# A change to a kernel

A Trainium2 kernel in raw Bass. Each change is traced through the code before it is run; then its result is given, and at the end why.

## The inputs

From the reference program:

~~~python
kernel_name = 'mk_hybrid_d2_jaxref_r8_6a40ac'
~~~

The reference program's inputs, by name, type and shape:

~~~text
L0_attn_a_x: float32 [1, 2048, 128]
L0_attn_a_W_r: float32 [128, 128]
L0_attn_a_W_k: float32 [128, 128]
L0_attn_a_W_v: float32 [128, 128]
L0_attn_a_W_w: float32 [128, 128]
L0_attn_a_W_o: float32 [128, 128]
L0_attn_a_u: float32 [16, 8]
L0_attn_a_tm_r: float32 [128]
L0_attn_a_tm_k: float32 [128]
L0_attn_a_tm_v: float32 [128]
L0_attn_a_tm_w: float32 [128]
L0_attn_a_ln_w: float32 [8]
L0_attn_a_ln_b: float32 [8]
L0_attn_b_W_qkv: float32 [384, 128]
L0_attn_b_W_out: float32 [128, 128]
L0_ffn_Wg: float32 [128, 8]
L0_ffn_bg: float32 [8]
L0_ffn_W1: float32 [8, 128, 256]
L0_ffn_b1: float32 [8, 256]
L0_ffn_W2: float32 [8, 256, 128]
L0_ffn_b2: float32 [8, 128]
L1_attn_a_W_q: float32 [128, 128]
L1_attn_a_W_k: float32 [128, 128]
L1_attn_a_W_v: float32 [128, 128]
L1_attn_a_b_q: float32 [128]
L1_attn_a_b_k: float32 [128]
L1_attn_a_b_v: float32 [128]
L1_attn_b_wq: float32 [128, 1024]
L1_attn_b_wk_down: float32 [128, 64]
L1_attn_b_wv_down: float32 [128, 64]
L1_attn_b_wk_up: float32 [32, 128]
L1_attn_b_wv_up: float32 [32, 128]
L1_attn_b_wo: float32 [1024, 128]
L1_ffn_W1: float32 [128, 512]
L1_ffn_b1: float32 [512]
L1_ffn_W2: float32 [512, 128]
L1_ffn_b2: float32 [128]
L1_ffn_ln_gamma: float32 [128]
L1_ffn_ln_beta: float32 [128]
L1_ffn_Wr: float32 [128, 8]
L1_ffn_br: float32 [8]
~~~

## The kernel

This version passes the check below. Parts that the changes do not touch are left out, as marked.

~~~python
from contextlib import ExitStack
import numpy as np
import concourse.bass as bass
from concourse import mybir
F32 = mybir.dt.float32
BF16 = mybir.dt.bfloat16
I32 = mybir.dt.int32
ALU = mybir.AluOpType
ACT = mybir.ActivationFunctionType
AX = mybir.AxisListType
RADD = bass.bass_isa.ReduceOp.add
P = 128
T = 2048
NT = T // P
CH = 512
NC = T // CH
TPC = CH // P
MASKED = -1.0e30
LOWEST = -3.0e38
class Stage:
    next_ln = None
    tiles_ahead = 0
    def sync(self, sp):
        pass
    def gpsimd(self, g):
        pass
    def tensor(self, pe):
        pass
    def scalar(self, s):
        pass
    def vector(self, v):
        pass
# ... lines 33 to 36 left out
class Chain:
    def __init__(self, eng, sem, base=0):
        self.eng, self.sem, self.base, self.n = eng, sem, base, 0
    def mark(self, ins):
        self.n += 1
        return ins.then_inc(self.sem, 1)
    def wait(self):
        self.eng.wait_ge(self.sem, self.base + self.n)
    def __call__(self, ins):
        self.mark(ins)
        self.wait()
class Kernel:
    def __init__(self, nc, ctx, dram):
        self.nc, self.ctx, self.d = nc, ctx, dram
        self.n_sem = 0
        sb = self.sb
        self.X = sb("X", [P, NT, P])
        self.H = sb("H", [P, NT, P])
        self.HT = sb("HT", [P, 1 + T])
        self.cst = sb("cst", [P, CST_COLS])
        self.gates = sb("gates", [P, NT, 8])
        self.experts_mem = ExpertsMemory(self)
        self.causal_mem = CausalMemory(self)
        self.router_mem = RouterMemory(self)
        self.ident = self.cst[:, 0:P]
# ... lines 62 to 67 stand in the diff
        self.identb = sb("identb", [P, P], BF16)
        self.onesb = sb("onesb", [P, P], BF16)
        self.zerosb = sb("zerosb", [P, 2], BF16)
        self.eps = sb("eps", [P, 1])
        self.PS = ctx.enter_context(nc.psum_tensor("PS", [P, 8, CH], F32))
    def sb(self, name, shape, dt=F32, ctx=None):
        return (ctx or self.ctx).enter_context(self.nc.sbuf_tensor("sb_" + name, shape, dt))
    def sem(self, name):
        self.n_sem += 1
# ... lines 77 to 83 stand in the diff
        self.mv = k.sb("mv", [P, NT, 2])
        self.sd = k.sb("sd", [P, NT])
        self.rstd = k.sb("rstd", [P, NT])
        self.uses = 0
        self.moments = k.sem("ln_moments")
        self.deviation = k.sem("ln_deviation")
        self.normed = k.sem("ln_normed")
        self.turned = k.sem("ln_turned")
        self.ready = k.sem("ln_ready")
        self.steps = k.sem("ln_steps")
class ExpertsMemory:
    def __init__(self, k):
        self.hid = [k.sem(f"hid{b}") for b in range(4)]
        self.hid_used = [k.sem(f"hid_used{b}") for b in range(4)]
        self.out = [k.sem(f"expert{b}") for b in range(2)]
        self.out_used = [k.sem(f"expert_used{b}") for b in range(2)]
        self.ready = k.sem("experts_ready")
        self.hid_count = self.out_count = self.ready_count = 0
class CausalMemory:
    def __init__(self, k):
        self.first = [k.sem(f"first{h}") for h in range(2)]
        self.filled = k.sem("filled")
        self.constants = k.sem("constants")
        self.vproj = k.sem("vproj")
        self.values = k.sem("values")
        self.rests = k.sem("rests")
        self.rounded = k.sem("rounded")
        self.uses = self.first_count = self.constant_count = self.rest_count = self.rounded_count = 0
class RouterMemory:
    def __init__(self, k):
        self.logits = k.sem("logits")
        self.read = k.sem("logits_read")
        self.shifted = k.sem("logits_shifted")
        self.exps = k.sem("router_exps")
        self.steps = k.sem("router_steps")
        self.uses = self.step_count = 0
        self.p = k.sb("rt_p", [P, NT, 8])
        self.a = k.sb("rt_a", [P, NT, 1])
        self.left = k.sb("rt_left", [P, NT, 8])
        self.sel = k.sb("rt_sel", [P, 2, NT, 8])
class LayerNorm(Stage):
    def __init__(self, k, src, dst, dst_t, src_ready, gamma=None, beta=None, banks=(0, 1, 2, 3)):
        self.k, self.src, self.dst, self.dst_t = k, src, dst, dst_t
        self.src_ready, self.gamma, self.beta, self.banks = src_ready, gamma, beta, banks
        self.mem = k.ln_mem
        self.use = self.mem.uses
        self.mem.uses += 1
        self.ready = self.mem.ready
        self.ahead = 0
    def statistics(self, v, n, tiles):
        for i in range(tiles):
            v.bn_stats(self.mem.stats[:, bass.ds(n + i, 1), :], self.src[:, bass.ds(n + i, 1), :]) \
                .then_inc(self.mem.steps, 1)
    def chunk_ready(self, c):
        return self.use * NC + c + 1
    @property
    def all_ready(self):
        return self.use * NC + NC
    def vector(self, v):
        m, first = self.mem, self.use * (NT + 1)
# ... lines 144 to 159 left out
    def tensor(self, pe):
        for c in range(NC):
            if self.banks[c] in self.banks[:c]:
                pe.wait_ge(self.ready, self.chunk_ready(c - 2))
            pe.wait_ge(self.mem.normed, self.chunk_ready(c))
            for i in range(TPC):
                ins = pe.transpose(self.k.PS[:, self.banks[c], i * P:(i + 1) * P], self.dst[:, c * TPC + i, :],
                                   self.k.ident)
            ins.then_inc(self.mem.turned, 1)
    def scalar(self, s):
# ... lines 170 to 172 left out
        for c in range(NC):
            s.wait_ge(m.turned, self.chunk_ready(c))
            out = self.dst_t[:, 1 + c * CH:1 + (c + 1) * CH]
            if self.gamma is None:
                s.activation(out, self.k.bank(self.banks[c]), ACT.Copy).then_inc(m.ready, 1)
            else:
                s.activation(out, self.k.bank(self.banks[c]), ACT.Identity, bias=self.beta,
                             scale=self.gamma).then_inc(m.ready, 1)
class Setup(Stage):
    STEPS = 13
    def __init__(self, k):
        self.k = k
        sb = k.sb
# ... lines 186 to 190 left out
        self.steps = k.sem("setup_steps")
        self.ready = k.sem("setup_ready")
        self.zeroed = k.sem("setup_zeroed")
# ... lines 194 to 210 left out
        k.woutT = sb("woutT", [P, 4, P])
        k.bv = sb("bv", [P, P])
# ... lines 213 to 218 stand in the diff
        sb = lambda n, sh, dt=F32: self.k.sb(n, sh, dt, ctx)
        self.k.wT = sb("wT", [P, 5, P])
        self.k.wvrep = sb("wvrep", [P, 8, P])
        self.rows = sb("rows", [32, P])
# ... lines 223 to 276 left out
    def sync(self, sp):
        sp.dma_start(self.k.X[:, :, :], self.k.d["L0_attn_a_x"][0].rearrange("(n p) d -> p n d", p=P)) \
            .then_inc(self.loaded_x, 16)
        early, rest = self.loads()
        for dst, src in early:
            sp.dma_start(dst, src).then_inc(self.loaded, 16)
        for dst, src in rest:
            sp.dma_start(dst, src).then_inc(self.loaded_rest, 16)
    def gpsimd(self, g):
        k = self.k
        g.memset(k.eps[:, :], 1e-5).then_inc(self.zeroed, 1)
        g.memset(k.onesb[:, :], 1.0).then_inc(self.zeroed, 1)
        g.memset(k.zerosb[:, :], 0.0).then_inc(self.zeroed, 1)
        g.memset(self.wpad[:, :, :, :], 0.0).then_inc(self.zeroed, 1)
        g.memset(k.HT[:, 0:1], 0.0).then_inc(self.zeroed, 1)
    def tensor(self, pe):
        k = self.k
        pe.wait_ge(self.loaded, self.n_loaded)
        for i in range(4):
            ins = pe.transpose(k.PS[:, 4, i * P:(i + 1) * P], self.wraw[:, i, :], k.ident)
        ins.then_inc(self.turned[0], 1)
        pe.transpose(k.PS[:, 5, 0:P], self.wraw[:, 4, :], k.ident)
        pe.transpose(k.PS[:, 5, P:P + 32], self.rows[:, :], k.cst[0:32, 0:32]).then_inc(self.turned[1], 1)
    def scalar(self, s):
        s.wait_ge(self.zeroed, self.n_zeroed)
    def copies(self, v):
        k, ch = self.k, Chain(v, self.steps)
# ... lines 304 to 316 left out
        v.sem_inc(self.ready, 1)
class SetupCopies(Stage):
    def __init__(self, k):
        self.k = k
    def vector(self, v):
        self.k.setup.copies(v)
class LaterWeights(Stage):
    def __init__(self, k):
        self.k, self.setup = k, k.setup
        self.turned = self.setup.turned
        self.copied = [k.sem(f"later_copied{i}") for i in range(2)]
        self.ready = k.sem("later_ready")
# ... lines 329 to 334 left out
    def gpsimd(self, g):
        k, s = self.k, self.setup
        g.wait_ge(s.loaded_rest, s.n_rest)
        g.wait_ge(s.loaded, s.n_loaded)
        g.wait_ge(s.zeroed, s.n_zeroed)
        g.tensor_copy(s.wpad[:, :, :, 0:8], s.wraw[:, 8, :].rearrange("p (g j d) -> p g j d", g=4, j=4)) \
            .then_inc(self.ready, 1)
# ... lines 342 to 352 stand in the diff
                pe.wait_ge(self.copied[n % 2], n // 2)
            for i, a in enumerate(ins_):
# ... lines 355 to 371 left out
    def scalar(self, act):
        k, s = self.k, self.setup
        n = 0
        for _, out in self.groups():
# ... lines 376 to 381 left out
        act.activation(s.wkupT[:, :], k.PS[:, 4, 0:32], ACT.Copy).then_inc(self.copied[0], 1)
        act.activation(s.wvupT[:, :], k.PS[:, 4, 32:64], ACT.Copy).then_inc(self.copied[0], 1)
# ... lines 384 to 389 left out
    def vector(self, v):
        k, s, ch = self.k, self.setup, Chain(v, self.setup.steps, self.setup.STEPS)
        v.wait_ge(s.loaded_rest, s.n_rest)
        split_rows(ch, v, s.row0[:, :, :], s.rowr[:, :, :], s.rowb[:, :, :], k.seed0[:, :, :], k)
        v.wait_ge(self.copied[0], 1)
        for i in range(2):
            for a in range(2):
                ch(v.tensor_copy(k.wqkvT[:, 3 + i, :].rearrange("p (m a) -> p m a", a=2)[:, :, a:a + 1],
                                 k.wqkvT[:, i, :].rearrange("p (m a) -> p m a", a=2)[:, :, 1 - a:2 - a]))
# ... lines 399 to 408 left out
class Perturb:
    def __init__(self, k):
        self.k = k
        sb = k.sb
        self.steps = k.sem("perturb_steps")
        self.ready = k.sem("perturb_ready")
# ... lines 415 to 434 left out
        ch = Chain(g, self.steps)
# ... lines 436 to 476 left out
        ch = Chain(g, self.steps)
# ... lines 478 to 500 left out
        ch = Chain(v, self.rows_split)
# ... lines 502 to 504 left out
    def __init__(self, perturb):
        self.perturb = perturb
    def gpsimd(self, g):
        self.perturb.gpsimd(g)
        g.wait_ge(self.perturb.ready, 16)
    def vector(self, v):
        self.perturb.split_b2(v)
class Rwkv(Stage):
    STEPS0, STEPS = 4, 7
    tiles_ahead = NT - TPC
    def __init__(self, k, ht, ln):
        self.k, self.ht, self.ln = k, ht, ln
        s = lambda n: k.sem("rwkv_" + n)
        self.mixed = s("mixed")
        self.projected = s("projected")
# ... lines 520 to 537 left out
        self.ready = s("ready")
        self.steps = s("steps")
        self.zeroed = s("zeroed")
    def alloc(self, ctx):
        sb = lambda n, sh: self.k.sb("rw_" + n, sh, ctx=ctx)
# ... lines 543 to 631 left out
        ch = Chain(v, self.steps, (NC - 1) * self.STEPS + self.STEPS0)
# ... lines 633 to 670 left out
    def gpsimd(self, g):
        def turn(c):
            for j in range(8):
                b = j % 2
                g.wait_ge(self.taken, c * 5 + 2)
                g.wait_ge(self.vrep_used[b], c * 4 + j // 2 + 1)
                g.wait_ge(self.kv_used[b], c * 4 + j // 2)
                g.tensor_tensor(self.kvj[:, b, :], self.kk[:, :], self.vj[:, b, :], ALU.mult).then_inc(self.kv[b], 1)
        each(g, NC, turn)
# ... lines 680 to 730 left out
    tiles_ahead = NT - TPC
    def __init__(self, k, name, ht, ln, router, w1, w2, b1, seed, func, experts, tiles,
                 needs=(), between=()):
        self.k, self.name, self.ht, self.ln, self.router = k, name, ht, ln, router
# ... lines 735 to 738 left out
        self.hid, self.hid_used, self.out, self.out_used, self.ready = m.hid, m.hid_used, m.out, m.out_used, m.ready
# ... lines 740 to 743 left out
    def alloc(self, ctx):
        self.g = self.k.sb(self.name + "_hidden", [P, 2, self.M, CH], ctx=ctx)
    def tensor(self, pe):
        k, E, M = self.k, self.E, self.M
        uses = E * M // 4
# ... lines 749 to 751 left out
        for sem, val in self.needs:
# ... lines 753 to 788 left out
        uses = E * M // 4
        for sem, val in self.needs:
# ... lines 791 to 828 left out
    def x_ready(self, c):
        return [(self.ready, self.ready0 + c + 1)]
class Router(Stage):
    def __init__(self, k, name, ht, ln, w, bias, top2):
        self.k, self.ht, self.ln, self.w, self.bias, self.top2 = k, ht, ln, w, bias, top2
        m = k.router_mem
        self.logits, self.shifted, self.exps, self.steps, self.read = m.logits, m.shifted, m.exps, m.steps, m.read
        self.nth, self.step0 = m.uses + 1, m.step_count
        m.uses += 1
        m.step_count += 22 if top2 else 6
    def tensor(self, pe):
        k = self.k
        pe.wait_ge(self.ln.ready, self.ln.all_ready)
        for n in range(NT):
            ins = pe.matmul(k.PS[:, 7, n * 8:(n + 1) * 8], self.ht[:, 1 + n * P:1 + (n + 1) * P], self.w,
                            start=True, stop=True)
        ins.then_inc(self.logits, 1)
    def scalar(self, s):
        m = self.k.router_mem
        s.wait_ge(self.shifted, self.nth)
        s.activation(m.p[:, :, :], m.p[:, :, :], ACT.Exp, scale=0.2 if self.top2 else 1.0).then_inc(self.exps, 1)
# ... lines 850 to 852 left out
        k, m, ch = self.k, self.k.router_mem, Chain(v, self.steps, self.step0)
# ... lines 854 to 889 left out
class CausalHeads(Stage):
    tiles_ahead = NT - TPC
    R = 3
    AHEAD = 3
    def __init__(self, k, name, ln, quads, sources, blocks, rows, kheads, value_w, vheads, vdim, scale, wout,
                 scratch, rotate, summed, rate):
        self.k, self.name, self.ln, self.NQ = k, name, ln, quads
        self.sources, self.blocks, self.rows, self.kheads = sources, blocks, rows, kheads
        self.value_w, self.vheads, self.vdim, self.scale = value_w, vheads, vdim, scale
        self.wout, self.scratch, self.rotate, self.summed = wout, scratch, rotate, summed
        self.rate = rate
        self.NP = 1 + max(b[0] for b in blocks[0])
        s = lambda n: k.sem(name + "_" + n)
        if rotate:
            self.table = s("table")
        self.projected = s("projected")
        self.split = s("split")
        self.stored = [s(f"stored{i}") for i in range(len(sources))]
        self.steps = s("steps")
        m, ns = k.causal_mem, len(sources)
        self.first, self.filled, self.constants = m.first, m.filled, m.constants
        self.vproj, self.values, self.rests, self.rounded = m.vproj, m.values, m.rests, m.rounded
# ... lines 912 to 926 left out
        self.ring_full = [s(f"ring_full{b}") for b in range(self.R)]
        self.ring_free = [s(f"ring_free{b}") for b in range(self.R)]
        self.maxima = s("maxima")
        self.max_rows = [s(f"max_rows{b}") for b in range(2)]
        self.scores = [s(f"scores{p}") for p in range(2)]
        self.exps = [s(f"exps{p}") for p in range(2)]
        self.weighted = s("weighted")
        self.moved = s("moved")
        self.normed = s("normed")
        self.ready = s("ready")
        self.units = [(c, kj) for c in range(NC) for kj in range((c + 1) * TPC)]
        self.plan = self.make_plan()
    def alloc(self, ctx):
        sb = lambda n, sh, dt=F32: self.k.sb(self.name + "_" + n, sh, dt, ctx)
        self.Q = sb("Q", [P, 2, 4, self.NP, T], BF16)
        self.K = sb("K", [P, 2, self.kheads, self.NP, T], BF16)
        self.vcols = self.vdim + (0 if self.summed else 1)
        self.V = sb("V", [P, NT, self.vheads, self.vcols])
        self.acc = sb("acc", [P, 4, CH]) if self.summed else None
        self.mp = sb("mp", [P, 2, NC, 4, TPC])
        self.neg = sb("neg", [P, 2, 4, TPC])
        self.negp = sb("negp", [P, 2, 4, 3, TPC], BF16)
        self.negT = sb("negT", [3 * 4 * TPC, 2, P], BF16)
        self.O = sb("O", [P, 2, CH])
        self.On = sb("On", [P, 2, CH])
        self.rec = sb("rec", [P, CH])
        self.sums = None if self.summed else sb("sums", [P, 4 * CH // P])
# ... lines 954 to 962 left out
    def chunk_maxima(self, g, c):
        items = []
        for i in range(TPC):
            for kc in range(c + 1):
                share = 1 if kc < c else TPC // (i + 1)
                items += [("max", g, c, i, kc, tuple(range(j, j + share))) for j in range(0, 4, share)]
        return items
    def make_plan(self):
        n = len(self.units)
        total = self.NQ * n
        items, due = [], []
# ... lines 974 to 977 left out
        def wanted(u):
            late = max(min(d, np.ceil(d - self.rate * max(0, first - self.AHEAD - u))) for first, d in due)
            steady = (due[-1][1] - start) * u / (due[-1][0] - self.AHEAD)
            return int(min(len(items), max(late, start + steady)))
        start = 0
        start = wanted(0)
        steps = [[] for _ in range(total + 7)]
        turn_at = dict((d, (i // NC, i % NC)) for i, (u, d) in enumerate(due))
        up_front, pending = [], []
        done = 0
# ... lines 988 to 998 left out
        relays = []
# ... lines 1000 to 1010 left out
        plan = [(None, it) for it in up_front]
        for u, mine in enumerate(steps):
# ... lines 1013 to 1027 left out
    def unit(self, u):
        g, i = divmod(u, len(self.units))
        c, kj = self.units[i]
        q0 = max(0, kj - c * TPC) * P
        return g, c, kj, q0
# ... lines 1033 to 1056 left out
        ring = 0
        for u, item in self.plan:
# ... lines 1059 to 1070 left out
        k, kind = self.k, item[0]
# ... lines 1072 to 1106 left out
        _, g, c = item
# ... lines 1108 to 1118 left out
        g, c, kj, q0 = self.unit(u)
# ... lines 1120 to 1137 left out
        g, c, kj, q0 = self.unit(u)
        n = self.chunk(g, c)
        last = (c + 1) * TPC - 1
# ... lines 1141 to 1178 left out
        total = self.NQ * len(self.units)
# ... lines 1180 to 1208 left out
    def gpsimd(self, g):
        if not self.summed:
            return
        for u in range(self.NQ * len(self.units)):
            self.add_weights(g, u, 0, slice(0, 3))
    def add_weights(self, eng, u, who, heads):
        quad, c, kj, q0 = self.unit(u)
# ... lines 1216 to 1223 left out
        new, acc = self.PT[:, u % 2, heads, q0:CH], self.acc[:, heads, q0:CH]
# ... lines 1225 to 1233 left out
        k, ch, ns = self.k, Chain(v, self.steps), len(self.sources)
# ... lines 1235 to 1265 left out
        ring = 0
        for u, item in self.plan:
# ... lines 1268 to 1285 left out
    def dve_item(self, v, ch, item, bank, ring):
        k, kind = self.k, item[0]
        b, uses = self.ring_bank(ring)
        free = self.ring_free[b]
        if kind == "max":
# ... lines 1291 to 1296 left out
            if (i, kc, heads[-1]) == (TPC - 1, c, 3):
# ... lines 1298 to 1302 left out
                ch(v.tensor_reduce(neg, self.mp[:, n % 2, 0:c + 1, :, :].rearrange("p k j i -> p j i k"), AX.X, ALU.max,
                                   negate=True))
# ... lines 1305 to 1310 left out
        elif kind == "turn":
            _, g, c = item
# ... lines 1313 to 1316 left out
        elif kind == "sum":
            _, g, c = item
# ... lines 1319 to 1331 left out
        else:
            _, g, c = item
            xc = k.X[:, c * TPC:(c + 1) * TPC, :]
# ... lines 1335 to 1340 left out
    def x_ready(self, c):
        return [(self.ready, c + 1)]
# ... lines 1343 to 1361 left out
    def sync(self, sp):
        ns = len(self.sources)
        heads, rows = self.shape
        sp.wait_ge(self.ln.mem.moments, self.ln.use + 1)
        if self.rotate:
            sp.dma_start(self.tab[:, :, :], self.k.d["rotation"]).then_inc(self.table, 16)
        for c in range(NC):
            cols = slice(c * CH, (c + 1) * CH)
            for i, (w, partner) in enumerate(self.sources):
                sp.wait_ge(self.split, c * ns + i + 1)
                for part in range(3):
                    d = rows // 3
                    sp.dma_start(self.scratch[i, :, part * d:(part + 1) * d, cols],
                                 self.parts[:, i, part, :]).then_inc(self.stored[i], 16)
        for sem in self.stored:
            sp.wait_ge(sem, 16 * self.split_dmas * NC)
        sp.wait_ge(self.constants, self.constants0 + self.n_constants)
        self.load_stacks(sp, 1, slice(0, T), self.stacked[1])
        for u, item in self.plan:
            if item[0] == "turn":
                _, g, c = item
                if c == NC - 1 and 2 <= g + 1 < self.NQ:
                    sp.wait_ge(self.weighted, g * len(self.units))
                    self.load_stacks(sp, g + 1, slice(0, T), self.stacked[(g + 1) % 2])
                n = self.chunk(g, c)
                b, uses = self.ring_bank(self.turned_at(g, c))
                sp.wait_ge(self.ring_free[b], uses + 1)
                for j in range(4):
                    sp.dma_start(self.Q[self.rows:self.rows + 3, g % 2, j, 0, c * CH:(c + 1) * CH],
                                 self.negT[3 * TPC * j:3 * TPC * (j + 1), n % 2, :]).then_inc(self.max_rows[n % 2], 16)
            elif item[0] in ("sums", "reciprocals"):
                n = self.chunk(*item[1:])
                rows = self.O[self.vdim::32, n % 2, :]
                if item[0] == "sums":
                    sp.wait_ge(self.moved, n + 1)
                    sp.dma_start(self.sums[:, :], rows).then_inc(self.sums_in, 16)
# ... lines 1398 to 1403 stand in the diff
        self.k, self.name, self.ln = k, name, ln
        s = lambda n: k.sem(name + "_" + n)
        self.projected = s("projected")
        self.q_ready = s("q_ready")
        self.k_ready = s("k_ready")
        self.vproj = s("vproj")
        self.values = s("values")
        self.tile = s("tile")
        self.scores = s("scores")
        self.maxima = s("maxima")
        self.exps = s("exps")
        self.turned = s("turned")
        self.moved = s("moved")
        self.weighted = s("weighted")
        self.added = s("added")
        self.steps = s("steps")
        self.scale = float(P ** -0.5)
    def alloc(self, ctx):
        sb = lambda n, sh, dt=F32: self.k.sb(self.name + "_" + n, sh, dt, ctx)
# ... lines 1423 to 1428 left out
        self.neg = sb("neg", [P, 2])
        self.sum = sb("sum", [P, 2])
        self.rec = sb("rec", [P, 2])
    def tensor(self, pe):
        k = self.k
        pe.wait_ge(self.ln.ready, self.ln.all_ready)
        def turn(c):
# ... lines 1436 to 1452 left out
        def scores(i, b):
# ... lines 1454 to 1477 left out
        def turn(t):
# ... lines 1479 to 1486 left out
    def scalar(self, s):
        k = self.k
        def turn(c):
# ... lines 1490 to 1496 left out
        def exps(i, b):
# ... lines 1498 to 1512 left out
        def turn(t):
# ... lines 1514 to 1523 left out
    def vector(self, v):
        k = self.k
        def turn(c):
# ... lines 1527 to 1536 left out
        def maxima(i, b, first=0):
            v.wait_ge(self.scores, i + 1)
            v.tensor_reduce(self.neg[:, b:b + 1], k.PS[:, 0:NC, :].rearrange("p c n -> p (c n)"), AX.X, ALU.max,
                            negate=True).then_inc(self.steps, 1)
# ... lines 1541 to 1543 left out
        def add(i, b, later=True):
# ... lines 1545 to 1551 left out
            v.scalar_tensor_tensor(xi, k.PS[:, 6 + b, 0:P], self.rec[:, b:b + 1], xi, ALU.mult, ALU.add) \
                .then_inc(self.added, 1)
        maxima(0, 0, first=1)
        def turn(t, later):
# ... lines 1556 to 1565 left out
        if self.next_ln:
            v.wait_ge(self.added, i)
            self.next_ln.statistics(v, i - 1, 1)
        v.wait_ge(self.weighted, i + 1)
        v.reciprocal(self.rec[:, 1:2], self.sum[:, 1:2]).then_inc(self.steps, 1)
        v.wait_ge(self.steps, 2 * NT)
        v.scalar_tensor_tensor(k.X[:, i, :], k.PS[:, 7, 0:P], self.rec[:, 1:2], k.X[:, i, :], ALU.mult, ALU.add) \
            .then_inc(self.added, 1)
    def x_ready(self, c):
        return [(self.added, (c + 1) * TPC)]
CST_ORDER = N_CST * P
CST_COLS = N_CST * P + 8
def constants():
# ... lines 1579 to 1581 left out
    same = (r[:, None] // 8 == r[None, :] // 8).astype(np.float32)
    c[:, P:2 * P] = same
    c[:, 2 * P:3 * P] = same / 8
    c[:, 3 * P:4 * P] = (r[:, None] // 32 == r[None, :] // 32) & (r[:, None] % 32 == 8)
    c[:, 4 * P:5 * P] = 1.0
    for j in range(8):
# ... lines 1588 to 1593 stand in the diff
    freqs = (np.float32(1.0) / np.float32(10000.0) ** (np.arange(0, 8, 2, dtype=np.float32) / np.float32(8))) \
        .astype(np.float32)
    ang = np.outer(freqs, np.arange(T, dtype=np.float32)).astype(np.float32)
    p = np.arange(P)
    a = ang[(p % 8) // 2]
    sign = np.where(p % 2 == 0, -1.0, 1.0).astype(np.float32)[:, None]
# ... lines 1600 to 1607 left out
def build(nc, d, upto=8, start=0):
    with ExitStack() as ctx:
# ... lines 1610 to 1613 left out
        x_ready = lambda c: [(k.setup.loaded_x, 16)]
        def norm():
            ln = LayerNorm(k, k.X, k.H, k.HT, x_ready)
# ... lines 1617 to 1622 left out
        def experts0(name):
            ln = norm()
# ... lines 1625 to 1631 left out
        def rope_attention():
            ln = norm()
# ... lines 1634 to 1642 left out
        def rwkv():
            stages.append(k.setup)
            ln = norm()
# ... lines 1646 to 1655 left out
        def full_attention():
            ln = norm()
# ... lines 1658 to 1662 left out
        def experts1(name, first):
            with ExitStack() as arena:
                ln = norm()
# ... lines 1666 to 1672 left out
                e = Experts(k, name, k.HT, ln, r, lambda e, m: k.w1[:, e, m * P:(m + 1) * P],
                            lambda e, m: k.w1b[:, e, m, :], lambda e, m: k.b1[:, e, m:m + 1], k.seed1,
                            ACT.Gelu_apprx_tanh, 2, 4, needs=[(perturb.rows_split, 8), (perturb.ready, 16)],
                            between=[inner, r])
                e.alloc(arena)
            stages.append(e)
# ... lines 1679 to 1689 stand in the diff
            return a.x_ready
        makers = [rwkv, lambda: experts0("moe1"), rope_attention, lambda: experts0("moe2"), full_attention,
                  lambda: experts1("ffn1", True), latent_attention, lambda: experts1("ffn2", int(start) == 7)]
        for make in makers[start:int(upto)]:
            x_ready = make()
# ... lines 1695 to 1698 left out
        def _(sp):
            for s in stages:
                s.sync(sp)
            for c in range(NC):
                for sem, val in x_ready(c):
                    sp.wait_ge(sem, val)
                sp.dma_start(out[:, c * TPC:(c + 1) * TPC, :], k.X[:, c * TPC:(c + 1) * TPC, :]) \
                    .then_inc(stored, 16)
            sp.wait_ge(stored, 16 * NC)
        @block.gpsimd
        def _(g):
# ... lines 1710 to 1712 left out
        def _(pe):
# ... lines 1714 to 1716 left out
        def _(act):
# ... lines 1718 to 1720 left out
        def _(v):
            for s in stages:
                s.vector(v)
# ... lines 1724 to 1730 stand in the diff
    nc = bacc.Bacc("TRN2", target_bir_lowering=False, num_devices=1)
    arrays = {f"in_{n}": np.ascontiguousarray(inputs[n]) for n in INPUTS}
    arrays["in_const"] = constants()
    arrays["in_rotation"] = rotation()
    d = {n[3:]: nc.dram_tensor(n, a.shape, F32, kind="ExternalInput").ap() for n, a in arrays.items()}
    d["out"] = nc.dram_tensor("out", (1, T, P), F32, kind="ExternalOutput").ap()
# ... lines 1737 to 1740 left out
~~~

## The check

Each version is built for the chip and then run in the instruction-level simulator with its race detector on. The run must end, and the outputs must be finite and agree with the reference within bounds. A version can fail by a data race, a semaphore race, a deadlock, NaN or inf, wrong values, a read of memory that it has not written, or a refusal by the build. The simulator fills memory that was never written with NaN and refuses most reads of bytes that still belong to an earlier tile. The race detector takes semaphore waits and drains, with what follows from them, as order. Queue order serves between TensorE's matmuls and transposes, except in the row-tile case below; on another engine it does not order a compute instruction's write after an earlier compute instruction's read, whatever the distance. It also counts as data races, when nothing orders them, two engines on one PSUM bank and 32-partition quadrant, reads included; two matmuls from different row tiles of one tiling mode into one bank and quadrant; and two Pool instructions in which different Q7 cores both read or both write the same 16 partitions, the cores being counted from each operand's start partition. A wait on an engine's compute instruction covers its earlier compute instructions. Most reads of SBUF or PSUM bytes last written under another tensor's name are refused, padding included.

## Change 1, to the kernel above

~~~diff
--- before.py
+++ after.py
@@ -62,6 +62,7 @@
         self.group_sum = self.cst[:, P:2 * P]
         self.group_mean = self.cst[:, 2 * P:3 * P]
         self.den_rope = self.cst[:, 3 * P:4 * P]
+        self.den_strip = self.cst[:, 15 * P:16 * P]
         self.ones_col = self.cst[:, 4 * P:4 * P + 32]
         self.mask_qk = sb("mask_qk", [P, P], BF16)
         self.mask_kq = sb("mask_kq", [P, P], BF16)
@@ -77,7 +78,7 @@
         return self.ctx.enter_context(self.nc.semaphore(name))
     def bank(self, b, cols=CH):
         return self.PS[:, b, 0:cols]
-N_CST = 5 + 8 + 2
+N_CST = 5 + 8 + 2 + 1
 class NormMemory:
     def __init__(self, k):
         self.stats = k.sb("stats", [P, NT, 6])
@@ -213,6 +214,7 @@
         k.w3 = sb("w3", [P, 3, P])
         k.wkv = sb("wkv", [P, 2, 64])
         k.wc = sb("wc", [P, 8, 32])
+        k.wkrep = sb("wkrep", [P, 2, 4, 32])
         k.wy = sb("wy", [P, 2, P])
         self.n_zeroed = 5
     def alloc(self, ctx):
@@ -342,11 +344,14 @@
         g.tensor_copy(k.identb[:, :], k.ident).then_inc(self.ready, 1)
         g.tensor_copy(k.mask_qk[:, :], k.cst[:, (5 + 8) * P:(6 + 8) * P]).then_inc(self.ready, 1)
         g.tensor_copy(k.mask_kq[:, :], k.cst[:, (6 + 8) * P:(7 + 8) * P]).then_inc(self.ready, 1)
+        for i in range(2):
+            g.tensor_copy(k.wkrep[:, i, :, :], k.wkv[:, 0, 32 * i:32 * i + 32].rearrange("p (a l) -> p a l", a=1)
+                          .broadcast_to([P, 4, 32])).then_inc(self.ready, 1)
     def tensor(self, pe):
         k, s = self.k, self.setup
         pe.wait_ge(s.loaded_rest, s.n_rest)
         pe.wait_ge(s.ready, 1)
-        pe.wait_ge(self.ready, 4)
+        pe.wait_ge(self.ready, 6)
         n = 0
         for ins_, _ in self.groups():
             if n >= 2:
@@ -1398,6 +1403,417 @@
                 else:
                     sp.wait_ge(self.inverted, n + 1)
                     sp.dma_start(rows, self.rec[:, 0:4 * CH // P]).then_inc(self.sums_out, 16)
+class StripHeads(Stage):
+    tiles_ahead = NT - TPC
+    R = 3
+    AHEAD = 3
+    PTS = 3
+    NQ = 2
+    D = 32
+    def __init__(self, k, name, ln, rate):
+        self.k, self.name, self.ln, self.rate = k, name, ln, rate
+        s = lambda n: k.sem(name + "_" + n)
+        self.projected = s("projected")
+        self.q_taken = s("q_taken")
+        self.k_taken = s("k_taken")
+        self.vproj = s("vproj")
+        self.values = s("values")
+        self.zeroed = s("zeroed")
+        self.steps = s("steps")
+        self.ring_full = [s(f"ring_full{b}") for b in range(self.R)]
+        self.ring_free = [s(f"ring_free{b}") for b in range(self.R)]
+        self.negated = s("negated")
+        self.pool_steps = s("pool_steps")
+        self.neg_split = s("neg_split")
+        self.scores = [s(f"scores{p}") for p in range(2)]
+        self.exps = [s(f"exps{p}") for p in range(2)]
+        self.weighted = s("weighted")
+        self.added = s("added")
+        self.moved = s("moved")
+        self.summed = s("summed")
+        self.sums_in = s("sums_in")
+        self.inverted = s("inverted")
+        self.sums_out = s("sums_out")
+        self.normed = s("normed")
+        self.ready = s("ready")
+        self.scale = float(P ** -0.5)
+        self.seq = [(c, g) for c in range(NC) for g in range(self.NQ)]
+        self.units = [(n, kj) for n, (c, g) in enumerate(self.seq) for kj in range((c + 1) * TPC)]
+        self.first = [self.units.index((n, 0)) for n in range(len(self.seq))] + [len(self.units)]
+        self.plan = self.make_plan()
+        self.ring = [it for u, it in self.plan if u is None]
+    def alloc(self, ctx):
+        sb = lambda n, sh, dt=F32: self.k.sb(self.name + "_" + n, sh, dt, ctx)
+        self.Q = sb("Q", [P, self.NQ, T])
+        self.K = sb("K", [P, self.NQ, T])
+        self.V = sb("V", [P, NT, self.NQ, self.D])
+        self.PT = sb("PT", [P, self.PTS, 4, CH])
+        self.acc = sb("acc", [P, 2, 4, CH])
+        self.mp = sb("mp", [P, 2, TPC, 4, NC])
+        self.neg = sb("neg", [P, 2, TPC, 4])
+        self.rest = sb("rest", [P, 2, TPC, 4])
+        self.negp = sb("negp", [P, 2, TPC, P], BF16)
+        self.negT = sb("negT", [P, 2, CH], BF16)
+        self.O = sb("O", [P, 2, CH])
+        self.On = sb("On", [P, 2, CH])
+        self.S = sb("S", [P, 2, CH])
+        self.sums = sb("sums", [P, 4 * CH // P])
+        self.rec = sb("rec", [P, 4 * CH // P])
+    def pe_sums(self, kj):
+        return kj % 3 == 0
+    def chunk_maxima(self, n):
+        c, g = self.seq[n]
+        return [("max", n, i, kc, j) for i in range(TPC) for kc in range(c + 1) for j in (2, 3, 0, 1)]
+    def make_plan(self):
+        total, last = len(self.units), len(self.seq)
+        items, due = [], []
+        for n in range(last):
+            items += self.chunk_maxima(n)
+            due.append((self.first[n], len(items)))
+        def wanted(u):
+            late = max(min(d, np.ceil(d - self.rate * max(0, first - self.AHEAD - u))) for first, d in due)
+            return int(min(len(items), max(late, 0)))
+        ends = dict((d, n) for n, (u, d) in enumerate(due))
+        steps = [[] for _ in range(total + 10)]
+        rests = [[] for _ in range(total + 10)]
+        relays = [[] for _ in range(total + 10)]
+        up_front, done = [], wanted(0)
+        for it in items[:done]:
+            up_front.append(it)
+        assert done >= due[0][1]
+        at = 0
+        for n in range(last):
+            if due[n][1] <= done:
+                at = n + 1
+        turn_after = [0] * last
+        for u in range(total):
+            while done < wanted(u + 1):
+                steps[u].append(items[done])
+                done += 1
+                if done in ends:
+                    turn_after[ends[done]] = u + 1
+        for n in range(at, last):
+            rests[min(max(turn_after[n], self.first[n - 1]), self.first[n] - 1)].append(("turn", n))
+        for n in range(last):
+            end = self.first[n + 1] - 1
+            rests[end + 2].append(("sum", n))
+            relays[end + 5].append(("reciprocals", n))
+            rests[end + 7].append(("den", n))
+            rests[end + 8].append(("out", n))
+        plan = [(None, it) for it in up_front]
+        for n in range(at):
+            plan.append((-1, ("split", n)))
+            plan.append((None, ("turn", n)))
+        ring = lambda part: [(None, it) for it in part]
+        for u in range(total + 10):
+            mine = steps[u]
+            a, b = (len(mine) + 3) // 4, (len(mine) + 1) // 2
+            if u < total:
+                plan.append((u, "scores0"))
+            plan += ring(mine[:a])
+            if u < total:
+                plan.append((u, "scores1"))
+            plan += ring(mine[a:b])
+            if 1 <= u <= total:
+                if self.pe_sums(self.units[u - 1][1]):
+                    plan.append((None, ("part", u - 1)))
+                plan.append((u - 1, "weighted"))
+            plan += [(u, it) for it in relays[u]]
+            plan += ring(mine[b:])
+            for it in rests[u]:
+                if it[0] == "turn":
+                    plan.append((u, ("split", it[1])))
+                plan.append((None, it))
+        return plan
+    def bank_of(self, ring):
+        return ring % self.R, ring // self.R
+    def unit(self, u):
+        n, kj = self.units[u]
+        c, g = self.seq[n]
+        return n, c, g, kj, max(0, kj - c * TPC) * P
+    def filled(self, eng, item):
+        b, uses = self.bank_of(self.ring.index(item))
+        eng.wait_ge(self.ring_full[b], uses + 1)
+    def emptied(self, eng, item):
+        b, uses = self.bank_of(self.ring.index(item))
+        eng.wait_ge(self.ring_free[b], uses + 1)
+    def tensor(self, pe):
+        k = self.k
+        for c in range(NC):
+            pe.wait_ge(self.ln.ready, self.ln.chunk_ready(c))
+            if c >= 2:
+                pe.wait_ge(self.q_taken, self.NQ * (c - 1))
+                pe.wait_ge(self.k_taken, self.NQ * (c - 1))
+            h = k.HT[:, 1 + c * CH:1 + (c + 1) * CH]
+            for g in range(self.NQ):
+                w = k.wc[:, 4 * g:4 * g + 4, :].rearrange("p h l -> p (h l)")
+                pe.matmul(k.bank(4 * (c % 2) + g), w, h, start=True, stop=True).then_inc(self.projected, 1)
+            for g in range(self.NQ):
+                w = k.wkrep[:, g, :, :].rearrange("p j l -> p (j l)")
+                pe.matmul(k.bank(4 * (c % 2) + 2 + g), w, h, start=True, stop=True).then_inc(self.projected, 1)
+        pe.wait_ge(self.q_taken, self.NQ * (NC - 1))
+        for n in range(NT):
+            at = n % 8 * 64
+            ins = pe.matmul(k.PS[:, n // 8, at:at + 64], k.HT[:, 1 + n * P:1 + (n + 1) * P], k.wkv[:, 1, :],
+                            start=True, stop=True)
+        ins.then_inc(self.vproj, 1)
+        pe.wait_ge(self.q_taken, self.NQ * NC)
+        pe.wait_ge(self.k_taken, self.NQ * NC)
+        pe.wait_ge(self.values, 1)
+        pe.wait_ge(self.zeroed, 1)
+        ring = 0
+        for u, item in self.plan:
+            if item == "scores0":
+                self.pe_scores(pe, u, 0)
+            elif item == "scores1":
+                self.pe_scores(pe, u, 1)
+            elif item == "weighted":
+                self.pe_weighted(pe, u)
+            elif u is None:
+                b, uses = self.bank_of(ring)
+                if uses:
+                    pe.wait_ge(self.ring_free[b], uses)
+                self.pe_item(pe, item, 5 + b).then_inc(self.ring_full[b], 1)
+                ring += 1
+    def pe_scores(self, pe, u, p):
+        k = self.k
+        n, c, g, kj, q0 = self.unit(u)
+        if p == 0 and kj == 0:
+            self.emptied(pe, ("turn", n))
+        if u:
+            pe.wait_ge(self.exps[p], u)
+        diag = kj >= c * TPC
+        pair = (2 * p, 2 * p + 1)
+        if diag:
+            for j in pair:
+                pe.matmul(k.PS[:, j, q0:q0 + P], k.identb[:, :], k.mask_kq[:, :], start=True, stop=False,
+                          skip_group_check=True)
+        for j in pair:
+            strip = slice(32 * j, 32 * j + 32)
+            pe.matmul(k.PS[:, j, q0:CH], self.K[strip, g, kj * P:(kj + 1) * P],
+                      self.Q[strip, g, c * CH + q0:(c + 1) * CH], start=not diag, stop=False, skip_group_check=True)
+        for j in pair:
+            rows = slice(32 * j, 32 * j + 3)
+            pe.matmul(k.PS[:, j, q0:CH], k.onesb[rows, :], self.negT[rows, n % 2, q0:CH], start=False, stop=True,
+                      skip_group_check=True).then_inc(self.scores[p], 1)
+    def pe_weighted(self, pe, u):
+        k = self.k
+        n, c, g, kj, q0 = self.unit(u)
+        if kj == 0 and n:
+            pe.wait_ge(self.moved, n)
+        for p in range(2):
+            pe.wait_ge(self.exps[p], u + 1)
+        for j in range(4):
+            ins = pe.matmul(k.PS[32 * j:32 * j + 32, 4, q0:CH], self.V[:, kj, g, :], self.PT[:, u % self.PTS, j, q0:CH],
+                            start=(kj == 0), stop=(kj == (c + 1) * TPC - 1))
+        ins.then_inc(self.weighted, 1)
+    def pe_item(self, pe, item, bank):
+        k, kind = self.k, item[0]
+        if kind == "max":
+            _, n, i, kc, j = item
+            c, g = self.seq[n]
+            strip = slice(32 * j, 32 * j + 32)
+            w = CH if kc < c else (i + 1) * P
+            q0 = c * CH + i * P
+            if kc == c:
+                pe.matmul(k.PS[:, bank, w - P:w], k.identb[:, :], k.mask_qk[:, :], start=True, stop=False,
+                          skip_group_check=True)
+            return pe.matmul(k.PS[:, bank, 0:w], self.Q[strip, g, q0:q0 + P], self.K[strip, g, kc * CH:kc * CH + w],
+                             start=kc < c, stop=True, skip_group_check=True)
+        if kind == "turn":
+            n = item[1]
+            pe.wait_ge(self.neg_split, n + 1)
+            for i in range(TPC):
+                ins = pe.transpose(k.PS[:, bank, :].bitcast(BF16)[:, i * P:(i + 1) * P], self.negp[:, n % 2, i, :],
+                                   k.identb[:, :])
+            return ins
+        if kind == "part":
+            u = item[1]
+            n, c, g, kj, q0 = self.unit(u)
+            for p in range(2):
+                pe.wait_ge(self.exps[p], u + 1)
+            for j in range(4):
+                ins = pe.matmul(k.PS[32 * j:32 * j + 32, bank, q0:CH], k.ones_col, self.PT[:, u % self.PTS, j, q0:CH],
+                                start=True, stop=True)
+            return ins
+        n = item[1]
+        c, g = self.seq[n]
+        if kind == "sum":
+            pe.wait_ge(self.added, self.pool_adds(self.first[n + 1]))
+            for j in range(4):
+                ins = pe.matmul(k.PS[32 * j:32 * j + 32, bank, self.acc0(c):CH], k.ones_col,
+                                self.acc[:, n % 2, j, self.acc0(c):CH], start=True, stop=True)
+            return ins
+        if kind == "den":
+            pe.wait_ge(self.sums_out, 16 * (n + 1))
+            return pe.matmul(k.bank(bank), k.den_strip, self.S[:, n % 2, :], start=True, stop=True)
+        pe.wait_ge(self.normed, n + 1)
+        for i in range(TPC):
+            ins = pe.matmul(k.PS[:, bank, i * P:(i + 1) * P], self.On[:, n % 2, i * P:(i + 1) * P], k.wy[:, g, :],
+                            start=True, stop=True)
+        return ins
+    def acc0(self, c):
+        return P if c == 0 else 0
+    def pool_adds(self, u):
+        return sum(not self.pe_sums(kj) for _, kj in self.units[:u])
+    def scalar(self, s):
+        k = self.k
+        for c in range(NC):
+            for g in range(self.NQ):
+                s.wait_ge(self.projected, 2 * self.NQ * c + g + 1)
+                s.activation(self.Q[:, g, c * CH:(c + 1) * CH], k.bank(4 * (c % 2) + g), ACT.Copy) \
+                    .then_inc(self.q_taken, 1)
+        s.wait_ge(self.vproj, 1)
+        s.activation(self.V[:, :, :, :].rearrange("p n g d -> p (n g d)"), k.PS[:, 0:2, :].rearrange("p b n -> p (b n)"),
+                     ACT.Copy).then_inc(self.values, 1)
+        total, ring = len(self.units), 0
+        for u, item in self.plan:
+            if item == "scores1":
+                self.act_exps(s, u)
+                n, kj = self.units[u]
+                if kj == 0 and n:
+                    self.act_move(s, n - 1)
+            elif u is None:
+                if item[0] == "turn":
+                    b, uses = self.bank_of(ring)
+                    s.wait_ge(self.ring_full[b], uses + 1)
+                    s.activation(self.negT[:, item[1] % 2, :], k.PS[:, 5 + b, :].bitcast(BF16)[:, 0:CH], ACT.Copy) \
+                        .then_inc(self.ring_free[b], 1)
+                ring += 1
+        self.act_move(s, len(self.seq) - 1)
+    def act_exps(self, s, u):
+        k = self.k
+        n, c, g, kj, q0 = self.unit(u)
+        if u >= self.PTS:
+            s.wait_ge(self.weighted, u - self.PTS + 1)
+            s.wait_ge(self.added, self.pool_adds(u - self.PTS + 1))
+        for p in range(2):
+            s.wait_ge(self.scores[p], 2 * (u + 1))
+            s.activation(self.PT[:, u % self.PTS, 2 * p:2 * p + 2, q0:CH], k.PS[:, 2 * p:2 * p + 2, q0:CH], ACT.Exp,
+                         scale=self.scale).then_inc(self.exps[p], 1)
+    def act_move(self, s, n):
+        s.wait_ge(self.weighted, self.first[n + 1])
+        if n >= 2:
+            s.wait_ge(self.normed, n - 1)
+        s.activation(self.O[:, n % 2, :], self.k.bank(4), ACT.Copy).then_inc(self.moved, 1)
+    def gpsimd(self, g):
+        g.memset(self.negp[:, :, :, :], 0.0).then_inc(self.zeroed, 1)
+        ch = Chain(g, self.pool_steps)
+        for u, item in self.plan:
+            if item == "weighted":
+                self.pool_add(g, u)
+            elif item[0] == "split" and u is not None:
+                self.pool_split(g, ch, item[1])
+    def pool_add(self, g, u):
+        n, c, quad, kj, q0 = self.unit(u)
+        if self.pe_sums(kj):
+            return
+        if kj == 1 and n >= 2:
+            self.filled(g, ("sum", n - 2))
+        if self.pool_adds(u):
+            g.wait_ge(self.added, self.pool_adds(u))
+        for p in range(2):
+            g.wait_ge(self.exps[p], u + 1)
+        new, acc = self.PT[:, u % self.PTS, :, q0:CH], self.acc[:, n % 2, :, q0:CH]
+        if kj == 1:
+            g.tensor_copy(acc, new).then_inc(self.added, 1)
+        else:
+            g.tensor_tensor(acc, acc, new, ALU.add).then_inc(self.added, 1)
+    def pool_split(self, g, ch, n):
+        part = lambda r: self.negp[:, n % 2, :, :].rearrange("p i (j r) -> p i j r", r=32)[:, :, :, r]
+        neg, rest = self.neg[:, n % 2, :, :], self.rest[:, n % 2, :, :]
+        g.wait_ge(self.zeroed, 1)
+        g.wait_ge(self.negated, n + 1)
+        if n >= 2:
+            self.filled(g, ("turn", n - 2))
+        ch(g.tensor_copy(part(0), neg))
+        ch(g.tensor_tensor(rest, neg, part(0), ALU.subtract))
+        ch(g.tensor_copy(part(1), rest))
+        g.tensor_tensor(part(2), rest, part(1), ALU.subtract).then_inc(self.neg_split, 1)
+    def vector(self, v):
+        k = self.k
+        for c in range(NC):
+            for g in range(self.NQ):
+                v.wait_ge(self.projected, 2 * self.NQ * c + self.NQ + g + 1)
+                v.tensor_copy(self.K[:, g, c * CH:(c + 1) * CH], k.bank(4 * (c % 2) + 2 + g)).then_inc(self.k_taken, 1)
+        ring = 0
+        for u, item in self.plan:
+            if u is None:
+                b, uses = self.bank_of(ring)
+                if item[0] != "turn":
+                    v.wait_ge(self.ring_full[b], uses + 1)
+                    self.dve_item(v, item, 5 + b, ring)
+                ring += 1
+            elif item[0] == "reciprocals":
+                n = item[1]
+                v.wait_ge(self.sums_in, 16 * (n + 1))
+                if n:
+                    v.wait_ge(self.sums_out, 16 * n)
+                v.reciprocal(self.rec[:, :], self.sums[:, :]).then_inc(self.inverted, 1)
+    def dve_item(self, v, item, bank, ring):
+        k, kind = self.k, item[0]
+        b, uses = self.bank_of(ring)
+        free = self.ring_free[b]
+        if kind == "max":
+            _, n, i, kc, j = item
+            c, g = self.seq[n]
+            w = CH if kc < c else (i + 1) * P
+            v.tensor_reduce(self.mp[:, n % 2, i, j:j + 1, kc], k.PS[:, bank, 0:w], AX.X, ALU.max).then_inc(free, 1)
+            if (i, kc, j) == (TPC - 1, c, 1):
+                for back in range(self.R):
+                    bb, used = self.bank_of(ring - back)
+                    v.wait_ge(self.ring_free[bb], used + 1)
+                if n >= 2:
+                    v.wait_ge(self.neg_split, n - 1)
+                v.tensor_reduce(self.neg[:, n % 2, :, :], self.mp[:, n % 2, :, :, 0:c + 1], AX.X, ALU.max, negate=True) \
+                    .then_inc(self.negated, 1)
+            return
+        if kind == "part":
+            n, c, g, kj, q0 = self.unit(item[1])
+            if kj == 0:
+                if n >= 2:
+                    self.filled(v, ("den", n - 2))
+                v.tensor_copy(self.S[:, n % 2, :], k.bank(bank)).then_inc(free, 1)
+            else:
+                self.emptied(v, ("part", item[1] - 3))
+                v.tensor_tensor(self.S[:, n % 2, q0:CH], self.S[:, n % 2, q0:CH], k.PS[:, bank, q0:CH], ALU.add) \
+                    .then_inc(free, 1)
+            return
+        n = item[1]
+        c, g = self.seq[n]
+        if kind == "sum":
+            a0, kjs = self.acc0(c), range((c + 1) * TPC)
+            self.emptied(v, ("part", self.first[n] + max(kj for kj in kjs if self.pe_sums(kj))))
+            v.tensor_tensor(self.S[:, n % 2, a0:CH], self.S[:, n % 2, a0:CH], k.PS[:, bank, a0:CH], ALU.add) \
+                .then_inc(free, 1)
+            v.wait_ge(free, uses + 1)
+            v.sem_inc(self.summed, 1)
+        elif kind == "den":
+            v.wait_ge(self.moved, n + 1)
+            if n >= 2:
+                self.filled(v, ("out", n - 2))
+            v.tensor_tensor(self.On[:, n % 2, :], self.O[:, n % 2, :], k.bank(bank), ALU.mult).then_inc(free, 1)
+            v.wait_ge(free, uses + 1)
+            v.sem_inc(self.normed, 1)
+        else:
+            xc = k.X[:, c * TPC:(c + 1) * TPC, :]
+            v.tensor_tensor(xc, xc, k.bank(bank).rearrange("p (n d) -> p n d", n=TPC), ALU.add).then_inc(free, 1)
+            if g == self.NQ - 1:
+                v.wait_ge(free, uses + 1)
+                v.sem_inc(self.ready, 1)
+                if c < NC - 1 and self.next_ln:
+                    self.next_ln.statistics(v, c * TPC, TPC)
+    def x_ready(self, c):
+        return [(self.ready, c + 1)]
+    def sync(self, sp):
+        for u, item in self.plan:
+            if u is not None and item[0] == "reciprocals":
+                n = item[1]
+                rows = self.S[0::32, n % 2, :]
+                sp.wait_ge(self.summed, n + 1)
+                sp.dma_start(self.sums[:, :], rows).then_inc(self.sums_in, 16)
+                sp.wait_ge(self.inverted, n + 1)
+                sp.dma_start(rows, self.rec[:, :]).then_inc(self.sums_out, 16)
 class FullHead(Stage):
     tiles_ahead = NT - 1
     def __init__(self, k, name, ln):
@@ -1588,6 +2004,7 @@
         c[:, (5 + j) * P:(6 + j) * P] = same * (r[None, :] % 8 == j)
     c[:, 13 * P:14 * P] = np.where(r[None, :] > r[:, None], MASKED, 0.0)
     c[:, 14 * P:15 * P] = np.where(r[:, None] > r[None, :], MASKED, 0.0)
+    c[:, 15 * P:16 * P] = (r[:, None] // 32 == r[None, :] // 32) & (r[:, None] % 32 == 0)
     c[:, CST_ORDER:] = 8 - np.arange(8)
     return c
 def rotation():
@@ -1679,11 +2096,7 @@
             return e.x_ready
         def latent_attention():
             ln = norm()
-            qb = [(0, 0, 0, 2), (0, 64, 0, 1), (1, 0, 0, 3)]
-            kb = [(0, 0, 0, 1), (0, 32, 0, 2), (1, 0, 2, 1), (1, 32, 1, 1), (1, 64, 0, 1)]
-            sources = [(k.wc[:, 4 * g:4 * g + 4, :].rearrange("p h l -> p (h l)"), None) for g in range(2)]
-            a = CausalHeads(k, "latent", ln, 2, sources + [(k.wkv[:, :, :].rearrange("p a l -> p (a l)"), None)], (qb, kb), 96, 1,
-                            k.wkv[:, 1, :], 2, 32, float(P ** -0.5), k.wy, d["latent_parts"], False, True, 4.5)
+            a = StripHeads(k, "latent", ln, 5.0)
             with ExitStack() as arena:
                 a.alloc(arena)
             stages.append(a)
@@ -1724,7 +2137,6 @@
 def scratch(nc, d):
     d["b2_scratch"] = nc.dram_tensor("b2_scratch", (2 * P,), F32).ap()
     d["rope_parts"] = nc.dram_tensor("rope_parts", (2, 16, 3 * 8, T), BF16).ap()
-    d["latent_parts"] = nc.dram_tensor("latent_parts", (3, 4, 3 * 32, T), BF16).ap()
 def kernel(**inputs):
     import concourse.bacc as bacc
     from concourse.bass_utils import run_bass_kernel_spmd
~~~

### Trace

1. Hunks in order.
- `den_strip` is a new view of `cst` columns 15P:16P.
- `N_CST` goes from 15 to 16, which widens `cst` by 512 bytes.
- `k.wkrep` [P,2,4,32] is new. Pool fills it with two copies, and the LaterWeights wait on PE rises from 4 to 6.
- `StripHeads` is new, with its own semaphores and buffers. It uses PSUM banks 0-3 for scores, 4 for output, and 5-7 as a ring. Its projections use banks 0-3 and 4-7 by chunk parity.
- `constants()` gains block 15.
- `latent_attention` builds `StripHeads` with rate 5.0. `latent_parts` is dropped.

2. Constants. Block 15 is 1 where r//32 matches and row r%32 is 0. `CST_ORDER = N_CST * P` = 2048 follows N_CST, so the tail of 8 columns moves with it. `self.cst[:, 15 * P:16 * P]` is 1920:2048, inside the tensor. As stationary operand it broadcasts S rows 0, 32, 64 and 96 to their quadrants, which is what "den" needs.

3. `wkrep`. Pool copies `k.wkv[:, 0, 32*i:...]`, each copy incrementing `self.ready`. Four printed Pool increments precede (wpad, identb, mask_qk, mask_kq), and two more give 6, matching `pe.wait_ge(self.ready, 6)`. Who writes `wkv`? If a DMA does, `g.wait_ge(s.loaded_rest, s.n_rest)` and `loaded` come first. The load lists are not printed, so its writer cannot be confirmed here.

4. Projection chunk parity. c=0 uses banks 0,1 for Q and 2,3 for K; c=1 uses 4..7; c=2 returns to 0..3 after `q_taken >= 2*(2-1)` = 2 and `k_taken >= 2`, which are the chunk 0 copies. c=3 waits for 4. Within the stage the banks are released properly. The value projection writes banks 0,1 after `q_taken >= 6`, covering chunk 2's Q copies. Its 16 outputs of 64 columns fill 1024 columns, and V is 16*2*32 = 1024.

5. What held banks 0-3 before chunk 0? `norm()` builds `LayerNorm(k, k.X, k.H, k.HT, x_ready)`, so `banks=(0, 1, 2, 3)` is the default. Its PE part transposes chunk c into bank c and increments `turned`. ScalarE then waits `m.turned` for chunk c, reads `self.k.bank(self.banks[c])` into HT, and increments `m.ready`.
- The banks are distinct, so PE never waits on `ready` inside the LayerNorm. After transposing chunk 3 it proceeds straight to StripHeads.

6. First trip of `StripHeads.tensor`. `pe.wait_ge(self.ln.ready, self.ln.chunk_ready(0))` is `use*4 + 1`: only ScalarE's copy out of bank 0 is known done.
- g=0: the matmul writes bank 0, which is covered.
- g=1: the matmul writes `k.bank(4 * 0 + 1)` = bank 1. ScalarE's LayerNorm copy for chunk 1 reads bank 1 and would raise `ready` to use*4+2. Nothing waited for that value.
- K for g=0 and g=1 writes banks 2 and 3, still the sources of chunks 2 and 3. Those reads raise `ready` to +3 and +4.

7. Could another wait order them? The only waits PE passes between are `normed` for chunks 0..3. Those precede the transposes, hence precede the ScalarE read of chunk 3 in bank 3, which itself needs `turned` after transpose 3. So for bank 3 no earlier wait can help: the read starts after PE's last LayerNorm transpose, and afterwards PE waits only for `ready` +1. The `q_taken` and `k_taken` waits are skipped for c<2. DVE and Pool give PE nothing here. The question stays open for banks 1 and 2 by the same lines, and for bank 3 it is settled whatever the omitted LayerNorm lines contain.
- The conflict is a PE write against a ScalarE read on one bank, all quadrants. The Trainium skill's PSUM page says that is a collision which the chip does not arbitrate, and that it needs a semaphore per bank. It is also an overwrite of chunk 3's transposed data before it is copied to HT.

8. Row tiles in scores. Bank j receives a full-height mask, then strip j (K=32), then K=3 at the same strip 32j. Row tile and bank go together, so two row tiles of one mode never share a bank. In the ring, each max item uses one strip, and the bank is reused only after `ring_free`. Start flags: on a diagonal the mask clears the whole bank's bits, so the strip matmul adds over the masked 128 columns and overwrites the rest. These hold.

9. Column tiles. "weighted" writes quadrant j of bank 4 with start at kj==0 and q0=0, so each quadrant's group is separate. `moved` n is awaited before the next start. Fine.

10. Sums. Units with kj%3==0 go through "part", the others through Pool adds. For c=0, acc begins at kj=1 with q0=128, matching `acc0` = P. PT slot u%3 is reused after `weighted` and `added`. A "part" is issued just before its unit's weighted matmuls on PE, so `weighted` covers its read.

11. Pool's first instruction, `g.memset(self.negp...)`, has no wait at all. The arena is reused, so it may cover bytes an earlier stage still reads. The earlier Pool waits and allocations are partly left out, so this is only a second suspicion, of the same kind.

12. Weighing: no operand seen is illegal for its engine, and no wait cycle appears in the printed lines. The certain fault is the chunk 0 projections entering banks 1-3 after only one LayerNorm chunk is known copied. The bank 3 pair is unordered on every schedule. Wrong values could follow, but the race detector reports the unordered pair first. The forecast is a data race on PSUM.

Verdict before the run: it fails with a data race (chance of passing: 7 in 100).

### Result

The version failed with a data race.

~~~text
RaceCondition: Single-core race (core 0)
WRITE(sb_latent_negp) without proper synchronization with prior op READ(sb_rope_On) which is PE instruction #3017, but this WRITE is only synchronized with PE instructions through #121.
Prior Instruction I-5748 :  PE Matmult wait:S[rope_normed]>=15 out=[dt.float32@PS_set+3584:[[4096, 128], [1, 128]]] in=[dt.float32@sb_woutT_set+384:[[512, 128], [1, 128]], dt.float32@sb_rope_On_set:[[1024, 128], [1, 128]]] start_tensor_calc=True stop_tensor_calc=True tile_size=(128, 128) tile_position=(0, 0) 
Current Instruction I-618 :  PL Memset wait:S[perturb_ready]>=16 out=[dt.bfloat16@sb_latent_negp_set:[[1024, 128], [1, 1024]]] mode=Const constant=0  update:S[latent_zeroed]++1
~~~

## Trying a fix

Step 11 found it: Pool's unguarded `negp` memset, I-618, knows PE only through #121, while PE #3017 (I-5748) reads `sb_rope_On` in the reused arena. The same late-guard slip lets chunk 0 projections enter banks 1 to 3, as step 7 argued; both need `all_ready`.

~~~diff
--- before.py
+++ after.py
@@ -1541,5 +1541,5 @@
         k = self.k
         for c in range(NC):
-            pe.wait_ge(self.ln.ready, self.ln.chunk_ready(c))
+            pe.wait_ge(self.ln.ready, self.ln.all_ready)
             if c >= 2:
                 pe.wait_ge(self.q_taken, self.NQ * (c - 1))
@@ -1698,4 +1698,5 @@
         s.activation(self.O[:, n % 2, :], self.k.bank(4), ACT.Copy).then_inc(self.moved, 1)
     def gpsimd(self, g):
+        g.wait_ge(self.ln.ready, self.ln.all_ready)
         g.memset(self.negp[:, :, :, :], 0.0).then_inc(self.zeroed, 1)
         ch = Chain(g, self.pool_steps)
~~~

The last LayerNorm copy on ScalarE follows PE's transposes, which follow every rope matmul, so Pool's wait covers #3017. PE's wait covers all reads of banks 0 to 3. Neither wait needs Pool or PE work behind it, so no cycle arises, and PE's `zeroed` wait keeps later `ready` increments behind Pool's. No space is added. The left-out writer of `wkv` and the row tiles in scores remain the main risks. Chance of passing: 77 in 100.

The patched version deadlocked.

~~~text
DeadlockException: Deadlock detected!
simulate(): machine quiescent with 10 timeline(s) still parked — deadlock:
  Core 0: ACT waits for PE, PE waits for ACT.
  The program has branches, so an instruction said to be still to come may never run.
  Core 0: ACT is stuck at I-11247 (Activation, kernel.py:1692): latent_scores0 (Sem235) is 20 and must be >= 22. PE I-7369 (Matmult, kernel.py:1597) would add 1, but comes 7 instructions after I-7361, where PE is stuck; 139 more instructions would add to it.
  Core 0: PE is stuck at I-7361 (EventSemaphore, just before kernel.py:1644): latent_ring_free2 (Sem231) is 31 and must be >= 32. ACT I-11322 (Activation, kernel.py:1680) would add 1, but comes 38 instructions after I-11247, where ACT is stuck; 95 more instructions would add to it.
[cut]
~~~

### A second try, on top of the first

The run ends in a new fault that the first one hid; it names no race, and neither added `all_ready` wait is in the reported cycle. PE at I-7361 needs `latent_ring_free2` at 32 and has 31. ACT at I-11247 needs `latent_scores0` at 22, the scores of unit 10. The message is cut before DVE, whose releases also feed that count. In `dve_item`, "part" of unit 8 (n=2, kj=0) waits for `("den", 0)` to be filled, since both use S slot 0. `first` begins 0, 4, 8, so the change's `rests[end + 7]` puts that "den" in step 3+7=10, while the "part" stands in step 9. DVE holds its ring bank for an item PE can reach only after unit 10's scores. "den" must come no later than step `first[n + 2]`; later groups already satisfy this.

~~~diff
--- before.py
+++ after.py
@@ -1499,5 +1499,6 @@
             rests[end + 2].append(("sum", n))
             relays[end + 5].append(("reciprocals", n))
-            rests[end + 7].append(("den", n))
+            reuse = self.first[n + 2] if n + 2 < last else total + 9
+            rests[min(end + 7, reuse)].append(("den", n))
             rests[end + 8].append(("out", n))
         plan = [(None, it) for it in up_front]
~~~

Only n=0 moves, to step 8, after the step's `reciprocals` relay and before the "part" of unit 8. PE's `sums_out` wait there needs only DVE and SP work already planned, and `moved` comes from step 4. For n=1, "den" stays at 14 against a "part" at 17. Other slot waits for acc, On and negp look backwards in the plan. A race or wrong value in the strips may still be hidden, since this stage never finished. Chance of passing: 77 in 100.

The patched version passed the check.

The run confirms the three edits together, simulator only, with none tested alone. They cure the faults, keeping the change. Given up are, among others, the overlap of chunk 0's projections with three LayerNorm copies, and two steps before "den" 0. "Both need `all_ready`" is false for Pool: `chunk_ready(0)` already covers the rope matmuls. "No later than step `first[n + 2]`" holds for n=0, where a "den" in `rests[9]` would be the third ring item after the "part". As a general rule it is too strict: with `R = 3`, "den" may stand up to two ring items after the "part".

## Why change 1 failed

Reused arena bytes need a path of semaphore waits or drains from each engine's last compute read or write of them to the new first writer, whatever name they carry. The check applies this rule, and the message shows it. The memset is new with this stage; the printed `CausalHeads.gpsimd` has none.

The deadlock has its own rule. PE fills the ring in plan order and DVE empties it in plan order, the "turn" items apart, which ScalarE empties. When DVE stops at one item to wait for a later one, PE can fill only the next `R - 1` = 2 items. A third needs the bank that DVE still holds, so the item waited for has to be one of those two or stand earlier.

A chip could be harmed by the memset too, though not run there: the Trainium skill's architecture page says the engines run in parallel and synchronize only through semaphores, and calls unsynced access to the same memory a real hazard. An early memset can zero rope data still in use.

The trace in hindsight. The verdict was right about a data race, but it rested on a different pair: steps 6, 7 and 12 decided it on PSUM banks 1 to 3, while the message names SBUF bytes. Step 11 saw the real line but called it "only a second suspicion".

Step 12 is false in "The forecast is a data race on PSUM", since the reported race is in SBUF. Its "no wait cycle appears in the printed lines" is false as well. Between "part" of unit 8 and "den" 0 lie two maxima, "sum" 1 and five more maxima; PE needs the part's bank for the third of these, "sum" 1.

The bank overlap follows from the code, but no run showed it. The patched version lacks it, because PE waits for `all_ready` before chunk 0.

To carry over. When a new stage puts its buffers in a reused arena, take each engine's first write there and find the wait linking it to the last readers and writers of those bytes in the earlier stages; an engine idle in between may have none. Where a consumer waits for a later ring item, count the ring items between.
